# A change to a kernel

A Trainium2 kernel in Tile for eight cores. Each change is traced through the code before it is run; then its result is given, and at the end why.

## The reference

~~~python
import numpy as np
import jax
import jax.numpy as jnp
def _softmax(x, axis=-1):
    return jax.nn.softmax(x, axis=axis)
def _gelu(x):
    return jax.nn.gelu(x, approximate=True)
def _silu(x):
    return jax.nn.silu(x)
def _sigmoid(x):
    return jax.nn.sigmoid(x)
def _layernorm(x, axis=-1, eps=1e-05):
    m = jnp.mean(x, axis=axis, keepdims=True)
    v = jnp.var(x, axis=axis, keepdims=True)
    return (x - m) / jnp.sqrt(v + eps)
def _scatter_add(tgt, idx, src, axis=0):
    return tgt.at[idx].add(src)
def _segment_sum(src, seg, n):
    return jax.ops.segment_sum(src, seg, n)
kernel_name = 'mk_rec_standalone_d1_rec_r8_53cfa7'
def setup_float32(seed: int=0):
    np.random.seed(seed)
    _w = jnp.asarray
    def _rec_inputs():
        import jax
        import jax.numpy as jnp
        _rk = jax.random.key(0)
        r_x = -0.000392918 + 0.999932 * jax.random.normal(jax.random.fold_in(_rk, 1), (2048, 32, 64), jnp.float32)
        return r_x
    r_x = _rec_inputs()
    def _L0_rec_setup():
        import jax, jax.numpy as jnp
        import numpy as np
        BATCH = 1024
        NUM_FIELDS = 32
        EMBED_DIM = 64
        NUM_IX = NUM_FIELDS * (NUM_FIELDS - 1) // 2
        key = jax.random.key(0)
        kx, kk = jax.random.split(key)
        x = jax.random.normal(kx, (BATCH, NUM_FIELDS, EMBED_DIM), dtype=jnp.float32)
        fan = EMBED_DIM + EMBED_DIM
        limit = float(np.sqrt(6.0 / fan))
        kernel = jax.random.uniform(kk, (EMBED_DIM, NUM_IX, EMBED_DIM), dtype=jnp.float32, minval=-limit, maxval=limit)
        return {'x': x, 'kernel': kernel}
    _L0_rec_all = _L0_rec_setup()
    _L0_rec_in = {k: v for k, v in _L0_rec_all.items() if k in ('kernel',)}
    del _L0_rec_all
    return {'r_x': r_x, 'L0_rec_kernel': _L0_rec_in['kernel']}
def reference_float32(r_x, L0_rec_kernel):
    import jax
    import jax.numpy as jnp
    def _L0_rec_ref(x, kernel):
        import jax, jax.numpy as jnp
        import numpy as np
        BATCH = 1024
        NUM_FIELDS = 32
        EMBED_DIM = 64
        NUM_IX = NUM_FIELDS * (NUM_FIELDS - 1) // 2
        num_fields = x.shape[1]
        row, col = np.triu_indices(num_fields, k=1)
        p = x[:, row]
        q = x[:, col]
        out = jnp.einsum('bni,oni,bno->bn', p, kernel, q)
        return out
    y = _L0_rec_ref(r_x, L0_rec_kernel)
    return y
_drawn_inputs = setup_float32
def setup_float32(seed=0):
    import zlib
    import numpy as np
    out = dict(_drawn_inputs(seed))
    spreads = {}
    factors = {}
    for name, (base, spread) in spreads.items():
        noise = np.random.default_rng([zlib.crc32(name.encode()), seed]).standard_normal(out[name].shape)
        drawn = base * np.exp(spread * noise) if base else spread * noise
        out[name] = jnp.asarray(drawn.astype(out[name].dtype))
    for name, factor in factors.items():
        out[name] = (out[name] * factor).astype(out[name].dtype)
    return out
def setup_inputs():
    return {k: jnp.asarray(v).astype(jnp.bfloat16) for k, v in setup_float32(0).items()}
def reference(**inputs):
    out = reference_float32(**{k: v.astype(jnp.float32) for k, v in inputs.items()})
    return jax.tree.map(lambda v: v.astype(jnp.bfloat16), out)
~~~

## The kernel

This version passes the check below.

~~~python
import ml_dtypes
import numpy as np
import concourse.bass as bass
import concourse.tile as tile
from concourse import mybir
F, E, B = 32, 64, 256
NIX = F * (F - 1) // 2
BF = mybir.dt.bfloat16
FP = mybir.dt.float32
def n0(r):
    return r * (F - 1) - r * (r - 1) // 2
def nof(r, c):
    return n0(r) + c - r - 1
CHUNKS = [(6, 15), (0, 5)]
def input_shard_spec():
    return {"r_x": (("core_a", "core_b", "hbm"), None, None)}
def chunk_plan(klo, khi):
    groups = []
    half = [[(k, c) for k in range(khi, klo - 1, -1) for c in range(17 + h * 0 + k - (15 - k) * (1 - h), 17 + k + h * (15 - k))] for h in (0, 1)]
    assert len(half[0]) == len(half[1])
    for i in range(0, len(half[0]), 2):
        groups.append([[("p", k, c) for k, c in half[h][i:i + 2]] for h in (0, 1)])
    diag = [("d", d, None) for d in range(khi // 2, klo // 2 - 1, -1)]
    for i in range(0, len(diag), 4):
        g = diag[i:i + 4]
        m = (len(g) + 1) // 2
        groups.append([g[:m], g[m:]])
    nlo, nhi = n0(2 * klo), n0(2 * khi + 2)
    slots = {}
    s = 0
    perm = {}
    for g in groups:
        for j in range(2):
            for h in range(2):
                if j < len(g[h]):
                    it = g[h][j]
                    slots[it] = s
                    for p in range(2):
                        if it[0] == "p":
                            n = nof(2 * it[1] + p, it[2])
                        else:
                            n = nof(4 * it[1] + 2 * p, 4 * it[1] + 2 * p + 1)
                        u, q, m = s // 128, s % 2, (s % 128) // 2
                        perm[(p, u, q * 64 + m)] = n - nlo
                    s += 1
    return groups, slots, s, perm, nlo, nhi
def kernel(tc, ins, outs):
    nc = tc.nc
    x, kern = ins["r_x"], ins["L0_rec_kernel"]
    out = outs[0]
    plans = [chunk_plan(*c) for c in CHUNKS]
    xf = x[:, :, :].rearrange("b f e -> b (f e)")
    kf = kern[:, :, :]
    with tc.sbuf_pool(name="const", bufs=1) as cp, tc.sbuf_pool(name="work", bufs=4) as wp, tc.psum_pool(name="acc", bufs=1) as accp, tc.psum_pool(name="mm", bufs=3) as mmp:
        xa = cp.tile([128, 16, B], BF, name="xa")
        xb = cp.tile([128, 16, B], BF, name="xb")
        xd = cp.tile([128, 8, B], BF, name="xd")
        sel = cp.tile([128, 127], BF, name="sel")
        nc.vector.memset(sel[:], 0.0)
        nc.vector.memset(sel[:, 63:64], 1.0)
        nc.sync.dma_start_transpose(xa[:], xf)
        nc.sync.dma_start(xb[0:64], xa[64:128])
        nc.sync.dma_start(xb[64:128], xa[0:64])
        nc.sync.dma_start(xd[0:64], xa[0:64, 0:16:2, :])
        nc.sync.dma_start(xd[64:128], xa[0:64, 1:16:2, :])
        kts = {}
        for k in range(15, -1, -1):
            ln = 16 - k
            nh = 2 if k < 15 else 1
            kt = cp.tile([128, 2 if k < 15 else 1, ln, E], BF, name=f"kt{k}")
            kts[k] = kt
            st = n0(2 * k)
            D = n0(2 * k + 1) - 1 - st
            for h in range(nh):
                o = st + h * (15 - k)
                for p in range(2 if k < 15 else 1):
                    nc.sync.dma_start(kt[h * 64:h * 64 + 64, p], kf[:, o + p * D:o + p * D + ln, :])
        perms = []
        for ci, (groups, slots, ns, perm, nlo, nhi) in enumerate(plans):
            nu = (ns + 127) // 128
            a = np.zeros((128, 2, nu, nhi - nlo), np.float32)
            for (p, u, s), n in perm.items():
                a[s, p, u, n] = 1.0
            t = nc.inline_tensor(a.astype(ml_dtypes.bfloat16).reshape(128, -1), name=f"permt{ci}")
            pt = cp.tile([128, 2, nu, nhi - nlo], BF, name=f"perm{ci}")
            nc.sync.dma_start(pt[:].rearrange("p a b c -> p (a b c)"), t[:, :])
            perms.append(pt)
        mine = cp.tile([128, 2, NIX], BF, name="mine")
        every = cp.tile([128, 8, 2 * NIX], BF, name="every")
        gi = 0
        for ci, (groups, slots, ns, perm, nlo, nhi) in enumerate(plans):
            nu = (ns + 127) // 128
            acc = [accp.tile([128, 2, B], FP, name=f"acc{p}") for p in range(2)]
            started = set()
            for g in groups:
                gi += 1
                nj = len(g[0])
                tp = mmp.tile([128, 2, 2, B], FP, name="tp")
                pr = wp.tile([128, 2, 2, B], BF, name="pr")
                for j in range(nj):
                    for p in range(2):
                        for h in range(2):
                            if j >= len(g[h]):
                                continue
                            kind, k, c = g[h][j]
                            dst = tp[p * 64:p * 64 + 64, h, j, :]
                            if kind == "p":
                                hs = h * 64
                                sl = c - (2 * k + 1) - h * (15 - k)
                                lhs = kts[k][hs:hs + 64, p, sl, :]
                                xs = xa if c % 2 == h else xb
                                rhs = xs[hs:hs + 64, c // 2, :]
                            else:
                                kk = 2 * k + p
                                lhs = kts[kk][0:64, 0, 0, :]
                                rhs = xb[0:64, kk, :]
                            nc.tensor.matmul(dst, lhs, rhs, start=True, stop=True, skip_group_check=True)
                if g[0][0][0] == "p":
                    ks = [g[0][j][1] for j in range(nj)]
                    src, kk = xa, ks
                else:
                    src, kk = xd, None
                staged = gi % 5 != 0
                if staged:
                    st = wp.tile([128, 2, 2, B], BF, name="st")
                    if len(g[1]) == nj:
                        nc.scalar.copy(st[:, :, 0:nj, :], tp[:, :, 0:nj, :])
                    else:
                        for h in range(2):
                            if g[h]:
                                nc.scalar.copy(st[:, h, 0:len(g[h]), :], tp[:, h, 0:len(g[h]), :])
                    inp = st
                else:
                    inp = tp
                for h in range(2) if kk is None or (nj == 2 and kk[0] != kk[1]) else [None]:
                    if kk is not None and h is None:
                        pa = xa[:, kk[0]:kk[0] + 1, :].unsqueeze(1).to_broadcast([128, 2, nj, B])
                        nc.vector.tensor_tensor(pr[:, :, 0:nj, :], inp[:, :, 0:nj, :], pa, op=mybir.AluOpType.mult)
                    elif kk is not None:
                        pa = xa[:, kk[h]:kk[h] + 1, :].to_broadcast([128, 2, B])
                        nc.vector.tensor_tensor(pr[:, :, h, :], inp[:, :, h, :], pa, op=mybir.AluOpType.mult)
                    else:
                        for j in range(len(g[h])):
                            d = g[h][j][1]
                            nc.vector.tensor_tensor(pr[:, h, j, :], inp[:, h, j, :], xd[:, d, :], op=mybir.AluOpType.mult)
                for j in range(nj):
                    for h in range(2):
                        if j >= len(g[h]):
                            continue
                        s = slots[g[h][j]]
                        u, q, m = s // 128, s % 2, (s % 128) // 2
                        for p in range(2):
                            nc.tensor.matmul(acc[p][q * 64:q * 64 + 64, u, :], sel[p * 64:p * 64 + 64, 63 - m:127 - m], pr[p * 64:p * 64 + 64, h, j, :],
                                             start=(p, q) not in started, stop=s >= ns - 2, skip_group_check=True)
                            started.add((p, q))
            accs = wp.tile([128, 2, 2, B], BF, name="accs")
            for p in range(2):
                nc.scalar.copy(accs[:, p, 0:nu, :], acc[p][:, 0:nu, :])
            op = mmp.tile([128, 2, 512], FP, name="tp")
            for bt in range(2):
                i = 0
                for p in range(2):
                    for u in range(nu):
                        nc.tensor.matmul(op[:, bt, 0:nhi - nlo], accs[:, p, u, bt * 128:bt * 128 + 128], perms[ci][:, p, u, :], start=i == 0, stop=i == 2 * nu - 1)
                        i += 1
                nc.vector.tensor_copy(mine[:, bt, nlo:nhi], op[:, bt, 0:nhi - nlo])
        with tc.collective(replica_groups=[list(range(8))], shared_outs=[every[:]], sems=1) as cc:
            (recv,) = cc.sems
            inc = cc.remote_dma_broadcast_einops(every[:], mine[:].rearrange("p a b -> p (a b)"), remote_sem=recv, repeat="R p f -> S p R f")
            cc.wait_inc(recv, inc, acquire=[every[:]])
        nc.sync.dma_start(out=out[:, :].rearrange("(r t p) n -> p r t n", r=8, t=2, p=128), in_=every[:].rearrange("p r (t n) -> p r t n", t=2))
~~~

## The check

Each version is built for the chip and then run in the instruction-level simulator with its race detector on. The run must end, and the outputs must be finite and agree with the reference within bounds. A version can fail by a data race, a semaphore race, a deadlock, NaN or inf, wrong values, a read of memory that it has not written, or a refusal by the build. The simulator fills memory that was never written with NaN and refuses most reads of bytes that still belong to an earlier tile. Tile gives a tile its slot at its first write; tiles of one tag take their slots in the order in which the code first writes them, while other ready work may be reordered; a deadlock over slots is found when the kernel is built. The race detector takes semaphore waits and drains, with what follows from them, as order. Queue order serves between TensorE's matmuls and transposes, except in the row-tile case below; on another engine it does not order a compute instruction's write after an earlier compute instruction's read, whatever the distance. It also counts as data races, when nothing orders them, two engines on one PSUM bank and 32-partition quadrant, reads included; two matmuls from different row tiles of one tiling mode into one bank and quadrant; and two Pool instructions in which different Q7 cores both read or both write the same 16 partitions, the cores being counted from each operand's start partition. A wait on an engine's compute instruction covers its earlier compute instructions. Most reads of SBUF or PSUM bytes last written under another tensor's name are refused, padding included.

## Change 1, to the kernel above

~~~diff
--- before.py
+++ after.py
@@ -3,169 +3,272 @@
 import concourse.bass as bass
 import concourse.tile as tile
 from concourse import mybir
+from concourse.masks import make_identity
+from concourse.replica_groups import get_cc_xor_peer_info
 F, E, B = 32, 64, 256
 NIX = F * (F - 1) // 2
 BF = mybir.dt.bfloat16
 FP = mybir.dt.float32
+MUL = mybir.AluOpType.mult
+ET = mybir.EngineType
+CHUNKS = [(4, 11), (0, 3), (12, 15)]
+LAG = 4
+HOLD = 3
+DIRECT = 13 / 62
 def n0(r):
     return r * (F - 1) - r * (r - 1) // 2
 def nof(r, c):
     return n0(r) + c - r - 1
-CHUNKS = [(6, 15), (0, 5)]
 def input_shard_spec():
     return {"r_x": (("core_a", "core_b", "hbm"), None, None)}
-def chunk_plan(klo, khi):
+class Group:
+    def __init__(self, ci):
+        self.ci = ci
+        self.cells = {}
+        self.diag = False
+def plan_chunk(ci, klo, khi):
     groups = []
-    half = [[(k, c) for k in range(khi, klo - 1, -1) for c in range(17 + h * 0 + k - (15 - k) * (1 - h), 17 + k + h * (15 - k))] for h in (0, 1)]
-    assert len(half[0]) == len(half[1])
-    for i in range(0, len(half[0]), 2):
-        groups.append([[("p", k, c) for k, c in half[h][i:i + 2]] for h in (0, 1)])
-    diag = [("d", d, None) for d in range(khi // 2, klo // 2 - 1, -1)]
-    for i in range(0, len(diag), 4):
-        g = diag[i:i + 4]
-        m = (len(g) + 1) // 2
-        groups.append([g[:m], g[m:]])
+    flat = [(k, j) for k in range(khi, klo - 1, -1) for j in range(1, 16 - k)]
+    for i in range(0, len(flat), 2):
+        g = Group(ci)
+        a, b = flat[i], flat[i + 1]
+        if b[0] < a[0]:
+            a, b = b, a
+        for jj, (k, j) in enumerate((a, b)):
+            for h in range(2):
+                g.cells[(h, jj)] = ("p", k, 2 * k + 2 * j + h)
+        groups.append(g)
+    dlo, dhi = klo // 2, khi // 2
+    g = Group(ci)
+    g.diag = True
+    for i, d in enumerate(range(dlo, dhi + 1)):
+        g.cells[(i // 2, i % 2)] = ("d", d, None)
+    groups.append(g)
     nlo, nhi = n0(2 * klo), n0(2 * khi + 2)
-    slots = {}
-    s = 0
-    perm = {}
+    slots, perm, s = {}, {}, 0
     for g in groups:
         for j in range(2):
             for h in range(2):
-                if j < len(g[h]):
-                    it = g[h][j]
-                    slots[it] = s
-                    for p in range(2):
-                        if it[0] == "p":
-                            n = nof(2 * it[1] + p, it[2])
-                        else:
-                            n = nof(4 * it[1] + 2 * p, 4 * it[1] + 2 * p + 1)
-                        u, q, m = s // 128, s % 2, (s % 128) // 2
-                        perm[(p, u, q * 64 + m)] = n - nlo
-                    s += 1
+                it = g.cells.get((h, j))
+                if it is None:
+                    continue
+                slots[it] = s
+                for p in range(2):
+                    if it[0] == "p":
+                        n = nof(2 * it[1] + p, it[2])
+                    else:
+                        n = nof(4 * it[1] + 2 * p, 4 * it[1] + 2 * p + 1)
+                    perm[(p, (s % 2) * 64 + s // 2)] = n - nlo
+                s += 1
+    assert s <= 128
     return groups, slots, s, perm, nlo, nhi
 def kernel(tc, ins, outs):
     nc = tc.nc
     x, kern = ins["r_x"], ins["L0_rec_kernel"]
     out = outs[0]
-    plans = [chunk_plan(*c) for c in CHUNKS]
-    xf = x[:, :, :].rearrange("b f e -> b (f e)")
-    kf = kern[:, :, :]
-    with tc.sbuf_pool(name="const", bufs=1) as cp, tc.sbuf_pool(name="work", bufs=4) as wp, tc.psum_pool(name="acc", bufs=1) as accp, tc.psum_pool(name="mm", bufs=3) as mmp:
+    plans = [plan_chunk(ci, *c) for ci, c in enumerate(CHUNKS)]
+    xf = x[:, :, :].rearrange("(t p) f e -> t p (f e)", p=128)
+    kap = kern[:, :, :]
+    with tc.sbuf_pool(name="const", bufs=1) as cp, tc.sbuf_pool(name="stp", bufs=4) as stp, tc.sbuf_pool(name="prp", bufs=LAG + HOLD + 3) as prp, tc.sbuf_pool(name="misc", bufs=2) as mp, tc.psum_pool(name="acc", bufs=1) as accp, tc.psum_pool(name="mms", bufs=2) as mms, tc.psum_pool(name="mmd", bufs=1) as mmd:
         xa = cp.tile([128, 16, B], BF, name="xa")
-        xb = cp.tile([128, 16, B], BF, name="xb")
         xd = cp.tile([128, 8, B], BF, name="xd")
         sel = cp.tile([128, 127], BF, name="sel")
+        ident = cp.tile([128, 128], BF, name="ident")
+        xn = [[cp.tile([128, 1024], BF, name=f"xn{hi}{t}") for t in range(2)] for hi in range(2)]
+        make_identity(nc, ident[:])
         nc.vector.memset(sel[:], 0.0)
         nc.vector.memset(sel[:, 63:64], 1.0)
-        nc.sync.dma_start_transpose(xa[:], xf)
-        nc.sync.dma_start(xb[0:64], xa[64:128])
-        nc.sync.dma_start(xb[64:128], xa[0:64])
-        nc.sync.dma_start(xd[0:64], xa[0:64, 0:16:2, :])
-        nc.sync.dma_start(xd[64:128], xa[0:64, 1:16:2, :])
         kts = {}
-        for k in range(15, -1, -1):
-            ln = 16 - k
-            nh = 2 if k < 15 else 1
-            kt = cp.tile([128, 2 if k < 15 else 1, ln, E], BF, name=f"kt{k}")
-            kts[k] = kt
-            st = n0(2 * k)
-            D = n0(2 * k + 1) - 1 - st
-            for h in range(nh):
-                o = st + h * (15 - k)
-                for p in range(2 if k < 15 else 1):
-                    nc.sync.dma_start(kt[h * 64:h * 64 + 64, p], kf[:, o + p * D:o + p * D + ln, :])
-        perms = []
-        for ci, (groups, slots, ns, perm, nlo, nhi) in enumerate(plans):
-            nu = (ns + 127) // 128
-            a = np.zeros((128, 2, nu, nhi - nlo), np.float32)
-            for (p, u, s), n in perm.items():
-                a[s, p, u, n] = 1.0
+        def load_x(hi, t, eng):
+            eng.dma_start(xn[hi][t][:], xf[t, :, hi * 1024:(hi + 1) * 1024])
+        def load_k(klo, khi):
+            nlo, nhi = n0(2 * klo), n0(2 * khi + 2)
+            kt = cp.tile([128, nhi - nlo, E], BF, name=f"kt{klo}")
+            for k in range(klo, khi + 1):
+                kts[k] = (kt, nlo)
+            src = bass.AP(kap.tensor, kap.offset + nlo * E, [[0, 2], [NIX * E, 64], [1, (nhi - nlo) * E]])
+            nc.sync.dma_start(kt[:].rearrange("p n e -> p (n e)"), src)
+        def kw(r, c, h):
+            kt, nlo = kts[r // 2]
+            return kt[h * 64:h * 64 + 64, nof(r, c) - nlo, :]
+        load_x(1, 0, nc.sync)
+        load_x(1, 1, nc.scalar)
+        load_k(11, 11)
+        load_k(10, 10)
+        load_k(9, 9)
+        load_x(0, 0, nc.sync)
+        load_x(0, 1, nc.sync)
+        load_k(8, 8)
+        load_k(6, 7)
+        load_k(4, 5)
+        for k in (3, 2, 1, 0):
+            load_k(k, k)
+        load_k(12, 15)
+        def load_xd(lo):
+            a = lo * 8
+            nc.sync.dma_start(xd[0:64, a // 2:a // 2 + 4, :], xa[0:64, a:a + 8:2, :])
+            nc.sync.dma_start(xd[64:128, a // 2:a // 2 + 4, :], xa[0:64, a + 1:a + 8:2, :])
+        perms = [cp.tile([128, 2, p[5] - p[4]], BF, name=f"perm{ci}") for ci, p in enumerate(plans)]
+        def load_perm(ci):
+            _, _, _, perm, nlo, nhi = plans[ci]
+            a = np.zeros((128, 2, nhi - nlo), np.float32)
+            for (p, s), n in perm.items():
+                a[s, p, n] = 1.0
             t = nc.inline_tensor(a.astype(ml_dtypes.bfloat16).reshape(128, -1), name=f"permt{ci}")
-            pt = cp.tile([128, 2, nu, nhi - nlo], BF, name=f"perm{ci}")
-            nc.sync.dma_start(pt[:].rearrange("p a b c -> p (a b c)"), t[:, :])
-            perms.append(pt)
-        mine = cp.tile([128, 2, NIX], BF, name="mine")
-        every = cp.tile([128, 8, 2 * NIX], BF, name="every")
-        gi = 0
-        for ci, (groups, slots, ns, perm, nlo, nhi) in enumerate(plans):
-            nu = (ns + 127) // 128
-            acc = [accp.tile([128, 2, B], FP, name=f"acc{p}") for p in range(2)]
-            started = set()
-            for g in groups:
-                gi += 1
-                nj = len(g[0])
-                tp = mmp.tile([128, 2, 2, B], FP, name="tp")
-                pr = wp.tile([128, 2, 2, B], BF, name="pr")
-                for j in range(nj):
+            nc.sync.dma_start(perms[ci][:].rearrange("p a c -> p (a c)"), t[:, :])
+        mine = [cp.tile([128, 2, p[5] - p[4]], BF, name=f"mine{ci}") for ci, p in enumerate(plans)]
+        every = [cp.tile([128, 8, 2, p[5] - p[4]], BF, name=f"every{ci}") for ci, p in enumerate(plans)]
+        def transposes(hi, k0, nk):
+            tp = mms.tile([128, nk, B], BF, name="tps")
+            for t in range(2):
+                for k in range(nk):
+                    nc.tensor.transpose(tp[:, k, t * 128:t * 128 + 128], xn[hi][t][:, (k0 + k - 8 * hi) * 128:(k0 + k - 8 * hi + 1) * 128], ident[:])
+            for i, k in enumerate(range(nk - 2, -1, -2)):
+                eng = nc.vector.tensor_copy if i % 2 else nc.scalar.copy
+                eng(xa[:, k0 + k:k0 + k + 2, :], tp[:, k:k + 2, :])
+        groups = [g for p in plans for g in p[0]]
+        ng = len(groups)
+        acc = {}
+        started = set()
+        def direct(gi):
+            g = groups[gi]
+            if g.diag:
+                return False
+            return int((gi + 1) * DIRECT + 0.5) > int(gi * DIRECT + 0.5)
+        prod, src = {}, {}
+        def mm1(gi):
+            g = groups[gi]
+            pool, nm = (mmd, "tpd") if direct(gi) else (mms, "tps")
+            tp = pool.tile([128, 2, 2, B], FP, name=nm)
+            src[gi] = tp
+            for j in range(2):
+                for p in range(2):
+                    for h in range(2):
+                        it = g.cells.get((h, j))
+                        if it is None:
+                            continue
+                        dst = tp[p * 64:p * 64 + 64, h, j, :]
+                        if it[0] == "p":
+                            _, k, c = it
+                            hs = h * 64
+                            lhs = kw(2 * k + p, c, h)
+                            rhs = xa[hs:hs + 64, c // 2, :]
+                        else:
+                            kk = 2 * it[1] + p
+                            lhs = kw(2 * kk, 2 * kk + 1, 1)
+                            rhs = xa[64:128, kk, :]
+                        nc.tensor.matmul(dst, lhs, rhs, start=True, stop=True, skip_group_check=True)
+        def partner(g):
+            if g.diag:
+                d = [it[1] for it in g.cells.values()]
+                return xd[:, d[0]:d[0] + len(d), :]
+            k0, k1 = g.cells[(0, 0)][1], g.cells[(0, 1)][1]
+            ap = xa[:, k0:k0 + 1, :] if k0 == k1 else xa[:, k0:k1 + 1, :]
+            if k0 == k1:
+                ap = ap.to_broadcast([128, 2, B])
+            return ap.unsqueeze(1).to_broadcast([128, 2, 2, B])
+        def view(g, t):
+            if g.diag:
+                return t[:].rearrange("p h j b -> p (h j) b")[:, 0:len(g.cells), :]
+            return t[:]
+        def stage(gi):
+            g = groups[gi]
+            if not direct(gi):
+                st = stp.tile([128, 2, 2, B], BF, name="st")
+                nc.scalar.copy(view(g, st), view(g, src[gi]))
+                src[gi] = st
+        def mult(gi):
+            g = groups[gi]
+            pr = prp.tile([128, 2, 2, B], BF, name="pr")
+            nc.vector.tensor_tensor(view(g, pr), view(g, src[gi]), partner(g), op=MUL)
+            prod[gi] = pr
+        def red(gi):
+            g = groups[gi]
+            ci = g.ci
+            _, slots, ns, _, _, _ = plans[ci]
+            if ci not in acc:
+                acc[ci] = [accp.tile([128, 2, B], FP, name=f"acc{p}") for p in range(2)]
+            for j in range(2):
+                for h in range(2):
+                    it = g.cells.get((h, j))
+                    if it is None:
+                        continue
+                    s = slots[it]
+                    q, m = s % 2, s // 2
                     for p in range(2):
-                        for h in range(2):
-                            if j >= len(g[h]):
-                                continue
-                            kind, k, c = g[h][j]
-                            dst = tp[p * 64:p * 64 + 64, h, j, :]
-                            if kind == "p":
-                                hs = h * 64
-                                sl = c - (2 * k + 1) - h * (15 - k)
-                                lhs = kts[k][hs:hs + 64, p, sl, :]
-                                xs = xa if c % 2 == h else xb
-                                rhs = xs[hs:hs + 64, c // 2, :]
-                            else:
-                                kk = 2 * k + p
-                                lhs = kts[kk][0:64, 0, 0, :]
-                                rhs = xb[0:64, kk, :]
-                            nc.tensor.matmul(dst, lhs, rhs, start=True, stop=True, skip_group_check=True)
-                if g[0][0][0] == "p":
-                    ks = [g[0][j][1] for j in range(nj)]
-                    src, kk = xa, ks
-                else:
-                    src, kk = xd, None
-                staged = gi % 5 != 0
-                if staged:
-                    st = wp.tile([128, 2, 2, B], BF, name="st")
-                    if len(g[1]) == nj:
-                        nc.scalar.copy(st[:, :, 0:nj, :], tp[:, :, 0:nj, :])
+                        nc.tensor.matmul(acc[ci][p][q * 64:q * 64 + 64, 0, :], sel[p * 64:p * 64 + 64, 63 - m:127 - m], prod[gi][p * 64:p * 64 + 64, h, j, :],
+                                         start=(ci, p, q) not in started, stop=s >= ns - 2, skip_group_check=True)
+                        started.add((ci, p, q))
+        accs = {}
+        def acc_out(ci):
+            a = mp.tile([128, 2, B], BF, name="accs")
+            accs[ci] = a
+            nc.scalar.copy(a[:, 0, :], acc[ci][0][:, 0, :])
+            nc.vector.tensor_copy(a[:, 1, :], acc[ci][1][:, 0, :])
+        def perm_out(ci):
+            w = plans[ci][5] - plans[ci][4]
+            for t in range(2):
+                o = acc[ci][t][:, 1, 0:w]
+                for p in range(2):
+                    nc.tensor.matmul(o, accs[ci][:, p, t * 128:t * 128 + 128], perms[ci][:, p, :], start=p == 0, stop=p == 1, skip_group_check=True)
+                eng = nc.vector.tensor_copy if t else nc.scalar.copy
+                eng(mine[ci][:, t, :], o)
+        with tc.manual_schedule(engines={ET.PE, ET.Activation, ET.DVE}):
+            transposes(1, 8, 8)
+            load_xd(1)
+            nextred = 0
+            blocked_until = 0
+            todo = {}
+            step = 0
+            while nextred < ng:
+                if step == 4:
+                    transposes(0, 4, 4)
+                if step == 14:
+                    transposes(0, 0, 4)
+                    load_xd(0)
+                if step < ng:
+                    mm1(step)
+                    stage(step)
+                for f in todo.pop(step, []):
+                    f()
+                if 0 <= step - 1 < ng:
+                    mult(step - 1)
+                cnt = 0
+                while cnt < 2 and nextred < ng and (nextred <= step - LAG) and step >= blocked_until and nextred < step:
+                    gi = nextred
+                    red(gi)
+                    nextred += 1
+                    cnt += 1
+                    if gi + 1 == ng or groups[gi + 1].ci != groups[gi].ci:
+                        ci = groups[gi].ci
+                        acc_out(ci)
+                        if gi + 1 == ng:
+                            perm_out(ci)
+                        else:
+                            todo.setdefault(step + 1, []).append(lambda ci=ci: perm_out(ci))
+                            blocked_until = step + HOLD
+                        break
+                step += 1
+        load_perm(0)
+        load_perm(1)
+        load_perm(2)
+        def oview(ci, r):
+            nlo, nhi = plans[ci][4], plans[ci][5]
+            return out[r * B:(r + 1) * B, nlo:nhi].rearrange("(t p) n -> p t n", p=128)
+        with tc.collective(replica_groups=[list(range(8))], shared_outs=[e[:] for e in every], sems=len(CHUNKS)) as cc:
+            cc.wait_entry_barrier(synchronizes=[])
+            for arm in tc.SwitchCoreId([ET.Pool, ET.SP], n=256):
+                rank = arm.logical % 8
+                node = arm.node_id_4
+                infos = [get_cc_xor_peer_info(arm.logical % 128 ^ r, r, node_id_4=node) if r else None for r in range(8)]
+                for ci in range(len(CHUNKS)):
+                    if rank:
+                        i = get_cc_xor_peer_info(arm.logical % 128, rank, node_id_4=node)
+                        cc.remote_dma(every[ci][:, rank], mine[ci][:], remote_sem=cc.sems[ci], pid=i.peer_pid, routing_id=i.peer_routing_id, dma_engine_mask=i.peer_dma_mask)
                     else:
-                        for h in range(2):
-                            if g[h]:
-                                nc.scalar.copy(st[:, h, 0:len(g[h]), :], tp[:, h, 0:len(g[h]), :])
-                    inp = st
-                else:
-                    inp = tp
-                for h in range(2) if kk is None or (nj == 2 and kk[0] != kk[1]) else [None]:
-                    if kk is not None and h is None:
-                        pa = xa[:, kk[0]:kk[0] + 1, :].unsqueeze(1).to_broadcast([128, 2, nj, B])
-                        nc.vector.tensor_tensor(pr[:, :, 0:nj, :], inp[:, :, 0:nj, :], pa, op=mybir.AluOpType.mult)
-                    elif kk is not None:
-                        pa = xa[:, kk[h]:kk[h] + 1, :].to_broadcast([128, 2, B])
-                        nc.vector.tensor_tensor(pr[:, :, h, :], inp[:, :, h, :], pa, op=mybir.AluOpType.mult)
-                    else:
-                        for j in range(len(g[h])):
-                            d = g[h][j][1]
-                            nc.vector.tensor_tensor(pr[:, h, j, :], inp[:, h, j, :], xd[:, d, :], op=mybir.AluOpType.mult)
-                for j in range(nj):
-                    for h in range(2):
-                        if j >= len(g[h]):
-                            continue
-                        s = slots[g[h][j]]
-                        u, q, m = s // 128, s % 2, (s % 128) // 2
-                        for p in range(2):
-                            nc.tensor.matmul(acc[p][q * 64:q * 64 + 64, u, :], sel[p * 64:p * 64 + 64, 63 - m:127 - m], pr[p * 64:p * 64 + 64, h, j, :],
-                                             start=(p, q) not in started, stop=s >= ns - 2, skip_group_check=True)
-                            started.add((p, q))
-            accs = wp.tile([128, 2, 2, B], BF, name="accs")
-            for p in range(2):
-                nc.scalar.copy(accs[:, p, 0:nu, :], acc[p][:, 0:nu, :])
-            op = mmp.tile([128, 2, 512], FP, name="tp")
-            for bt in range(2):
-                i = 0
-                for p in range(2):
-                    for u in range(nu):
-                        nc.tensor.matmul(op[:, bt, 0:nhi - nlo], accs[:, p, u, bt * 128:bt * 128 + 128], perms[ci][:, p, u, :], start=i == 0, stop=i == 2 * nu - 1)
-                        i += 1
-                nc.vector.tensor_copy(mine[:, bt, nlo:nhi], op[:, bt, 0:nhi - nlo])
-        with tc.collective(replica_groups=[list(range(8))], shared_outs=[every[:]], sems=1) as cc:
-            (recv,) = cc.sems
-            inc = cc.remote_dma_broadcast_einops(every[:], mine[:].rearrange("p a b -> p (a b)"), remote_sem=recv, repeat="R p f -> S p R f")
-            cc.wait_inc(recv, inc, acquire=[every[:]])
-        nc.sync.dma_start(out=out[:, :].rearrange("(r t p) n -> p r t n", r=8, t=2, p=128), in_=every[:].rearrange("p r (t n) -> p r t n", t=2))
+                        tot = sum(bin(i.peer_dma_mask).count("1") for i in infos if i)
+                        nc.sync.dma_start(oview(ci, 0), mine[ci][:])
+                        cc.wait_inc(cc.sems[ci], tot, acquire=[every[ci][:]])
+                        nlo, nhi = plans[ci][4], plans[ci][5]
+                        for t in range(2):
+                            nc.sync.dma_start(out[B:, nlo:nhi].rearrange("(r t p) n -> t p r n", p=128, t=2)[t], every[ci][:, 1:, t, :])
~~~

### Trace

1. The diff, in its order:
- Imports `make_identity` and `get_cc_xor_peer_info`. Constants: three `CHUNKS`, `LAG`, `HOLD`, `DIRECT`.
- `plan_chunk` replaces `chunk_plan`: a `Group` with `cells[(h, j)]`, and one accumulator column block, `s <= 128`.
- Pools: SBUF `stp`, `prp`, `misc`; PSUM `acc` (tags acc0, acc1), `mms` (tag tps, 2 bufs), `mmd` (tag tpd, 1 buf).
- Loads: `xn` tiles plus TensorE transposes replace the DMA transpose; `xb` goes; `load_k` reads each row range into both partition halves.
- `perms[ci]` are allocated early; `load_perm` is a function that fills them.
- Compute is traced inside `tc.manual_schedule` over PE, Activation and DVE. Three `load_perm` calls follow that block.
- The collective sends each core's `mine[ci]` to rank 0, which writes `out`.

2. Group counts. For (4, 11), k=11..4 give 4+5+6+7+8+9+10+11 = 60 entries, 30 groups and one diagonal. For (0, 3): 12+13+14+15 = 54, 27 groups and one diagonal. For (12, 15): 1+2+3 = 6, 3 groups and one diagonal. All counts are even, so `flat[i + 1]` exists. Total `ng` is 63. Slots: 120+4 = 124, 108+2 = 110, 12+2 = 14, all under the assert. Widths: n0(8)=220, n0(24)=468, n0(32)=496, so 248, 220 and 28, each fitting the 256-column half of acc.

3. Does `xa[:, k0:k1 + 1, :]` ever span more than two rows? Pairs straddle only neighbouring k: in the last chunk (14,1) pairs with (13,1), swapped to k0=13, k1=14. The span is at most two, so the broadcast shape holds.

4. Arithmetic for a pair. Column `c = 2k + 2j + h` has parity h, and `xa[hs:hs + 64, c // 2, :]` holds field c at that half. `lhs` is row 2k+p; the product lands on partitions p*64 and is multiplied by `xa[:, k]`, whose half p is field 2k+p. The diagonal takes field 2kk+1 from `xa[64:128, kk, :]` and field 2kk from `xd`. Both match the einsum.

5. PSUM total. acc0 and acc1 are 2 KiB each, two banks. tps is 2·2·256·4 = 4 KiB, two banks, twice: four. tpd: two. The sum is exactly 8 banks. The first transpose tile is 8·256·2 = 4 KiB and fits the tps slot.

6. Could row tiles collide in one bank? In `mm1`, `h` selects both the row half and the 2 KiB bank of `tp[..., h, j, :]`; the diagonal always uses rows 64..127. In `red`, rows p*64 go to `acc[ci][p]`, a separate bank. Within one tile, no bank sees two row tiles of one tiling mode there.

7. Are x halves ready when used? Groups 0..10 cover k=11..8, with columns c//2 of at least 9, all from `transposes(1, 8, 8)`. Group 11 has k=7 and its mult comes at step 12, after `transposes(0, 4, 4)` at step 4. Group 15 starts k=6. Chunk (0, 3) begins at group 31, after step 14's transposes. Diagonal group 30 needs `xd[2:6]`: entries 4 and 5 come from `load_xd(1)`, 2 and 3 from `load_xd(0)` at step 14. Order holds in the traced code.

8. Ring pressure. `red` of group 0 is at step 4; about one group per step follows. A chunk end blocks three steps, after which two per step are allowed. Unreduced products stay within LAG + HOLD plus a little, against `bufs=LAG + HOLD + 3` = 10. tpd has one slot, but direct groups are four or five apart and `mult` follows one step later, so that slot is freed first.

9. Accumulator reuse. `acc_out` copies `[:, 0, :]` of both banks; `perm_out` then writes `[:, 1, 0:w]` with `start=p == 0`. The Trainium skill's PSUM page says such a start clears the bits of the whole bank, not the data; the sums are already copied out, so nothing is lost. The next chunk's `red` is held by `blocked_until = step + HOLD`, after `perm_out` at step+1, so the acc slot hand-over is in order too.

10. Who writes `perms[ci]` before `perm_out` reads it? The read is `nc.tensor.matmul(o, accs[ci][...], perms[ci][:, p, :], ...)`. The tile is created by `cp.tile(..., name=f"perm{ci}")`, which writes nothing. The only writer is the `nc.sync.dma_start(perms[ci]...)` inside `load_perm`. Defining that function issues no DMA; the calls are `load_perm(0)`, `load_perm(1)`, `load_perm(2)`, placed after the `with tc.manual_schedule` block.

11. Are the `perm_out` calls perhaps delayed past those lines? The `todo` lambdas run in `for f in todo.pop(step, []): f()`, inside the while loop. For chunk 0, the last reduction is group 30, at about step 34, so its `perm_out` is called at about step 35. Chunk 1's is called near the end of the loop. Chunk 2's is direct: `if gi + 1 == ng: perm_out(ci)`. All three are thus traced before any `load_perm`.

12. Could scheduling put the SP DMA first anyway? Tile takes read-after-write from the access history in traced order. With the matmul traced first, the later DMA is a write after that read and must wait for the matmul. Since a tile takes its slot at its first write, the matmul also reads a tile with no slot given by a writer. So the dependency makes the order wrong on every schedule rather than merely allowing it.

13. What would follow from that read? Unwritten bytes are NaN in the simulator, and the check separately names a read of memory not written. Whether the builder or the simulator reports it first is not printed; either way the fault is a read before the first write.

14. Remaining places. `every[ci][:, 0]` is never written, but rank 0 reads only `every[ci][:, 1:, t, :]` and stores its own `mine`. Only rank 0 writes `out`; how the check collects outputs is not printed. The `load_k` source has dims 2, 64 and n against 128 partitions, equal element counts in the same order; how the builder matches them is not shown.

15. Weighing. Layout, banks, rings and pair arithmetic close. The certain fault is `perm_out` reading `perms[ci]` ahead of its only writer, first at chunk 0. The forecast is a failure by a read of never-written memory; NaN or a refusal at build are the lesser alternatives.

Verdict before the run: it reads memory that it has not written, or goes out of bounds (chance of passing: 4 in 100).

### Result

The version read memory that it had not written, or went out of bounds.

~~~text
concourse.bass_interp.WorkerFailure: Worker process crashed during simulation: 1 (exit code 1), 2 (exit code 1), 3 (exit code 1), 4 (exit code 1), 5 (exit code 1), 6 (exit code 1), 7 (exit code 1), 8 (exit code 1)
Worker 1 raised RuntimeError: Attempt to read data for sbuf tensor perm0_155 (id: 25) accessed memory that's uninitialized
(The other workers' errors are in this exception's `raised`, and on stderr.)
~~~

## Trying a fix

Step 10 found it: the message's perm0_155 is `perms[0]`, read by `perm_out(0)` before `load_perm(0)` is traced. The same late calls affect perm1 and perm2. Each fill must be traced before its read, so all three move ahead of `tc.manual_schedule`.

~~~diff
--- before.py
+++ after.py
@@ -214,4 +214,7 @@
                 eng = nc.vector.tensor_copy if t else nc.scalar.copy
                 eng(mine[ci][:, t, :], o)
+        load_perm(0)
+        load_perm(1)
+        load_perm(2)
         with tc.manual_schedule(engines={ET.PE, ET.Activation, ET.DVE}):
             transposes(1, 8, 8)
@@ -250,7 +253,4 @@
                         break
                 step += 1
-        load_perm(0)
-        load_perm(1)
-        load_perm(2)
         def oview(ci, r):
             nlo, nhi = plans[ci][4], plans[ci][5]
~~~

Each `perms[ci]` then has its writer traced before the matmul, so the matmul waits for that DMA. The tiles and their space stay the same, and SP only issues three loads earlier. The first fault stopped the run before the collective, so the remote counts or the output written by rank 0 alone could still hide a second one. The bank, slot and arithmetic accounts close, which makes a pass likely. Chance of passing: 87 in 100.

The patched version passed the check.

The run confirms that the three loads, traced ahead of the compute block, clear the fault and that it hid no second one in the simulator; the patched version was not run on a chip. The patch cures the fault. It gives up no part of the change, only the loads' place behind `load_xd` in the traced SP order. Calling `load_perm(ci)` at the head of `perm_out(ci)` would likely do too, but was not run.

## Why change 1 failed

The deciding rule is that a read needs an earlier write: Tile draws dependencies from the accesses as traced, so a load traced after the matmul gives it nothing to wait for. That the late load waits for the matmul instead is likely; the message does not show it. The rule comes from the message and the code. Before the change, the loop that made each `pt` issued its DMA at once, ahead of all compute. A chip would be harmed too (not run): the permutation matmul would multiply by whatever SBUF held, and `mine` would carry wrong numbers to the output.

The trace in hindsight. The forecast of the trace was right. Step 10 decided it, by setting the only writer against the place of its calls; steps 11 and 12 closed the escapes through the `todo` lambdas and through scheduling. The result settles step 13's doubt: the simulator reported the read, not the build.

Step 8 is false where it says that direct groups are "four or five apart". With `DIRECT = 13 / 62`, index 30 meets the test but is a diagonal group, which `direct` rejects, so 26 is followed by 35. That gap is nine, and the slot conclusion stands. Step 8 is also off where it says that a chunk end "blocks three steps": chunk 0 ends at step 34, so `blocked_until` is 37 and only steps 35 and 36 reduce nothing. The ring still has room.

Step 14's output collection and `load_k` source rested on unprinted lines; the patched version keeps both, so the check accepts them.

To carry over. When a load moves into a helper function, find where the helper is called and compare that with the first traced read of its tile; a Tile read traced before the only write gets no wait on it.
